# A change to a kernel

A Trainium2 kernel in raw Bass. Each change is traced through the code before it is run; then its result is given, and at the end why.

## The inputs

From the reference program:

~~~python
kernel_name = 'mk_decoder_preln_d2_seqx_r8_9b6d20'
~~~

The reference program's inputs, by name, type and shape:

~~~text
x: float32 [16, 128, 128]
ctx_1024: float32 [16, 77, 128]
mask_SxS2_bk1: bool [128, 77]
L0_attn_Wq: float32 [128, 128]
L0_attn_Wk: float32 [128, 128]
L0_attn_Wv: float32 [128, 128]
L0_attn_Wo: float32 [128, 128]
L0_xattn_W_q: float32 [128, 1024]
L0_xattn_W_k: float32 [128, 1024]
L0_xattn_W_v: float32 [128, 1024]
L0_xattn_W_o: float32 [1024, 128]
L0_ffn_weight: float32 [128, 128]
L0_ffn_bias: float32 [128]
L1_attn_Wg: float32 [128, 128]
L1_attn_bg: float32 [128]
L1_attn_Wv: float32 [128, 128]
L1_attn_bv: float32 [128]
L1_attn_Wd: float32 [128, 128]
L1_attn_bd: float32 [128]
L1_xattn_Wq: float32 [128, 128]
L1_xattn_bq: float32 [128]
L1_xattn_Wk: float32 [128, 128]
L1_xattn_bk: float32 [128]
L1_xattn_Wv: float32 [128, 128]
L1_xattn_bv: float32 [128]
L1_xattn_Wo: float32 [128, 128]
L1_xattn_bo: float32 [128]
L1_ffn_norm_gamma: float32 [128]
L1_ffn_slot_norm_gamma: float32 [128]
L1_ffn_slot_embeds: float32 [8, 64, 128]
L1_ffn_w1: float32 [8, 128, 512]
L1_ffn_b1: float32 [8, 512]
L1_ffn_w2: float32 [8, 512, 128]
L1_ffn_b2: float32 [8, 128]
~~~

## The kernel

This version passes the check below. Parts that the changes do not touch are left out, as marked.

~~~python
from collections import namedtuple
from contextlib import ExitStack
import numpy as np
import concourse.bass as bass
from concourse import mybir
F32, BF16, F16, I32, U8 = (mybir.dt.float32, mybir.dt.bfloat16, mybir.dt.float16, mybir.dt.int32, mybir.dt.uint8)
FP8 = mybir.dt.float8e4
ALU = mybir.AluOpType
ACT = mybir.ActivationFunctionType
AX = mybir.AxisListType
B, S, D = 16, 128, 128
H, DK = 16, 8
HD = 64
C2 = 77
NG, HG = 4, 4
NCH = H * HD // 128
E, SL, HID = 8, 64, 512
NHC = HID // 128
HEADS = (6, 5, 5)
FIRST = (0, 6, 11)
COLS = H * C2
PC = 10
# ... lines 23 to 28 left out
AHEAD = 12
BG, BV, BD, BQ, GAMMA, SGAMMA, BVX, B1 = range(8)
N_ROWS = B1
def wait(eng, sem, value):
    if isinstance(value, int) and value <= 0:
        return
    eng.wait_ge(sem, value)
def inside(k, n):
    return not isinstance(k, int) or 0 <= k < n
def valid(b):
    return inside(b, B)
# ... lines 40 to 48 left out
def Sems(nc, ctx, prefix, names):
    return namedtuple("Sems", names)(*[ctx.enter_context(nc.semaphore(f"{prefix}_{n}")) for n in names.split()])
# ... lines 51 to 64 left out
SCALE_STEPS, RMS_STEPS = 4, 8
def scale_step(dve, m, first, last, step, rms=False):
# ... lines 67 to 70 left out
    var, veps, rstd, tmp, ssq = m.mv[:, cut, 1], m.veps[:, cut], m.rstd[:, cut], m.tmp16[:, cut], m.ssq[:, cut]
# ... lines 72 to 88 left out
def row_scale(dve, m, first, last, rms=False):
    for step in range(RMS_STEPS):
        scale_step(dve, m, first, last, step, rms)
STATS_OF = ("first", "self", "wide", "lin", "scan", "cross")
def row_stats(dve, m, b):
    dve.bn_stats(m.bn[:, b, :], m.x[:, b, :]).then_inc(m.s_stats, 1)
def stats_done(dve, m, stage, n):
    dve.wait_ge(m.s_stats, B * STATS_OF.index(stage) + n)
def normalise(dve, m, out, b, **how):
    return dve.tensor_scalar(out, m.x[:, b, :], m.mv[:, b, 0:1], m.rstd[:, bass.ds(b, 1)], ALU.subtract, ALU.mult, **how)
# ... lines 99 to 104 left out
def load_block(nc, ctx, m, d):
    s = Sems(nc, ctx, "ld", "ident self_w rot ones")
    rows = (d.L1_attn_bg, d.L1_attn_bv, d.L1_attn_bd, d.L1_xattn_bq, d.L1_ffn_norm_gamma, d.L1_ffn_slot_norm_gamma,
# ... lines 108 to 110 left out
        def _(sp):
            for g in range(4):
                sp.dma_start(m.x[:, 4 * g:4 * g + 4, :], d.x[4 * g:4 * g + 4].rearrange("b t f -> t b f")).then_inc(m.s_x[g], 16)
            sp.dma_start(m.headmask[:, :], d.headmask).then_inc(m.s_first, 16)
            sp.dma_start(m.quarter[:, :], d.quarter).then_inc(m.s_first, 16)
            sp.dma_start(m.wo0[:, :], d.L0_attn_Wo).then_inc(m.s_first, 16)
        @block.scalar
        def _(act):
            act.dma_start(m.ident[:, :], d.ident).then_inc(s.ident, 16)
            act.dma_start(m.wqk[:, 0, :], d.L0_attn_Wq).then_inc(s.self_w, 16)
            act.dma_start(m.wqk[:, 1, :], d.L0_attn_Wk).then_inc(s.self_w, 16)
            act.dma_start(m.wv0[:, :], d.L0_attn_Wv).then_inc(m.s_first, 16)
            act.dma_start(m.rope[:, :, :, :], d.rope).then_inc(m.s_first, 16)
            act.wait_ge(s.ones, 1)
            act.activation(m.scrap[:, :], m.ones[:, 0:1], ACT.Exp).then_inc(s.ones, 1)
        @block.gpsimd
        def _(pool):
            pool.memset(m.causal[:, :, :], 0.0).then_inc(m.s_causal, 1)
            pool.wait_ge(m.s_causal, 1)
            pool.affine_select(out=m.causal[:, :, :], in_=m.causal[:, :, :], compare_op=ALU.is_ge, fill=MASKED, base=0,
                               pattern=[[0, HG], [-1, 128]], channel_multiplier=1).then_inc(m.s_causal, 1)
# ... lines 132 to 147 left out
    def loads(sp):
# ... lines 149 to 166 left out
def keys_block(nc, ctx, m):
# ... lines 168 to 170 left out
    with ExitStack() as tmp, nc.Block() as block:
        sb = lambda n, sh, dt: tmp.enter_context(nc.sbuf_tensor(n, sh, dt))
# ... lines 173 to 187 left out
        def _(pe):
# ... lines 189 to 195 left out
            for n in range(6):
                i, half = divmod(n, 2)
# ... lines 198 to 202 left out
            for n in range(8):
                kind, half, odd = n // 4, n // 2 % 2, n % 2
                rows = slice(64 * odd, 64 * odd + 64)
# ... lines 206 to 228 left out
        def _(act):
# ... lines 230 to 234 left out
            act.activation(m.vec[:, :], pW[:, 0:NV], ACT.Copy).then_inc(s.vec_c, 1)
            for n in range(6):
                i, half = divmod(n, 2)
                act.wait_ge(s.turn, n + 1)
                act.activation(wT[:, i, 4 * half:4 * half + 4, :], ps[n % 4][:, :].rearrange("p (c n) -> p c n", c=4),
                               ACT.Copy).then_inc(s.turned, 1)
            for n in range(8):
                kind, half, odd = n // 4, n // 2 % 2, n % 2
                act.wait_ge(s.fold, n + 1)
                own = bass.ds(8 * half + odd, 4, 2)
                act.activation((m.score_w if kind == 0 else m.value_w)[:, own, :], pF[odd][:, :, :], ACT.Copy,
                               scale=float(HD) ** -0.5 if kind == 0 else 1.0).then_inc(s.folded, 1)
            for g in range(B // KB):
                act.wait_ge(s.kT, g + 1)
                act.activation(m.ck[:, 1, KB * g:KB * g + KB, :], ps[g][:, 0:KB * C2].rearrange("p (b k) -> p b k", b=KB),
                               ACT.Copy).then_inc(s.kTc, 1)
            act.wait_ge(s.wt, 1)
            act.activation(m.ffn_wT[:, :], pW[:, 0:128], ACT.Copy).then_inc(s.vec_c, 1)
            act.wait_ge(s.sn_t, 1)
            act.wait_ge(s.prep, 3)
            act.activation(m.snT[:, :], pSn[:, :], ACT.Copy, scale=m.gg[:, 0:1]).then_inc(s.vec_c, 1)
            act.wait_ge(s.bias, 1)
            act.activation(m.cross_bias[:, :], pF[0][:, 0, :], ACT.Copy).then_inc(s.biasc, 1)
# ... lines 258 to 262 left out
        def _(dve):
# ... lines 264 to 268 left out
            link(dve.tensor_scalar(w8[:, 1, :], w_clip[:, 1, :], 0.5, None, ALU.mult, saturate=False))
            link(dve.tensor_copy(w_val[:, 0, :], w8[:, 0, :]))
            link(dve.tensor_scalar(w_val[:, 1, :], w8[:, 1, :], 2.0, None, ALU.mult))
            link(dve.tensor_tensor(w_big[:, :], m.w_raw[:, :], m.w_raw[:, :], ALU.mult))
            link(dve.tensor_scalar(w_big[:, :], w_big[:, :], 128.0 ** 2, None, ALU.is_gt))
            dve.copy_predicated(w_val[:, 0, :], w_big[:, :].bitcast(I32), w_val[:, 1, :]).then_inc(s.prep, 1)
            link(dve.tensor_tensor(slots2[:, :, :], m.slots[:, :, :], m.slots[:, :, :], ALU.mult))
            link(dve.tensor_reduce(ss[:, :], slots2[:, :, :], AX.X, ALU.add))
            link(dve.tensor_scalar(ss[:, :], ss[:, :], 1e-24, None, ALU.max))
            rsqrt_seed(dve, link, rs[:, :], ss[:, :])
            for _ in range(3):
                rsqrt_newton(dve, link, rs[:, :], ss[:, :], t4[:, :])
            link(dve.tensor_scalar(rs[:, :], rs[:, :], float(D) ** 0.5, None, ALU.mult))
            dve.tensor_tensor(slots2[:, :, :], m.slots[:, :, :], rs[:, :].unsqueeze(2).broadcast_to([128, 4, 128]),
                              ALU.mult).then_inc(s.prep, 1)
            dve.wait_ge(s.vec_c, 1)
            dve.tensor_tensor(m.gg[:, :], m.vec[:, GAMMA:GAMMA + 1], m.vec[:, SGAMMA:SGAMMA + 1], ALU.mult).then_inc(s.prep, 1)
            dve.tensor_copy(bv_rows[:, :], m.vec[:, BVX:BVX + 1].broadcast_to([128, 128])).then_inc(s.bvb, 1)
            dve.tensor_scalar(m.half_b[:, 0:1], m.vec[:, BG:BG + 1], 0.5, None, ALU.mult).then_inc(s.bf, 1)
            dve.tensor_scalar(m.half_b[:, 1:2], m.vec[:, BD:BD + 1], 0.5, None, ALU.mult).then_inc(s.bf, 1)
            dve.tensor_scalar(m.half_b[:, 2:3], m.vec[:, BQ:BQ + 1], float(DK) ** -0.5, None, ALU.mult).then_inc(s.bf, 1)
# ... lines 290 to 296 stand in the diff
    PSCALE = 2048.0
    W = 3 * DK + 1
    with ExitStack() as tmp, nc.Block() as block:
        sb = lambda n, sh, dt=F32: tmp.enter_context(nc.sbuf_tensor(f"cross_{n}", sh, dt))
        pb = lambda n, sh, dt=F32: tmp.enter_context(nc.psum_tensor(f"cross_{n}", sh, dt))
        xn, xnT = sb("xn", [128, 2, 128]), sb("xnT", [128, 128])
        qk = sb("qk", [128, 2, 128])
        kmask = sb("kmask", [128, 2, H, C2])
        vx = sb("vx", [128, 3, H, W], BF16)
        vf, vr = sb("vf", [128, 2, H, DK]), sb("vr", [128, H, DK])
        prob = sb("prob", [128, NG, HG, K])
        p1, p2 = sb("p1", [128, NG, HG, 128], F16), sb("p2", [128, NG, HG, 128], F16)
        mx = sb("mx", [128, 2, HG])
        rec = sb("rec", [128, H])
        raw, att, attT = sb("raw", [128, 128]), sb("att", [128, 128]), sb("attT", [128, 128])
        pS = [pb(f"pS{i}", [128, 512]) for i in range(3)]
        pT = [pb(f"pT{i}", [128, HG, 128]) for i in range(2)]
        pX, pO, pY = pb("pX", [128, 4, 128]), pb("pO", [128, 512]), pb("pY", [128, 128])
        XT, Q, V, AT = (pX[:, i, :] for i in range(4))
        SC = lambda v: pS[v % 3][:, 0:HG * K].rearrange("p (a b) -> p a b", a=HG)
        O = pO[:, 0:H * W].rearrange("p (h w) -> p h w", h=H)
        heads = lambda x: x.rearrange("p (h w) -> p h w", h=H)
        N = B + 4
        group = lambda v: 0 <= v < NG * B
        @block.tensor
        def _(pe):
            def score(v):
                if group(v):
                    b, g = divmod(v, NG)
                    wait(pe, s.q, b + 1)
                    wait(pe, s.km, v + 1)
                    wait(pe, s.ex, v - 2)
                    pe.matmul(SC(v), qk[:, b % 2, :], kmask[:, b % 2, HG * g:HG * g + HG, :], start=True, stop=True).then_inc(s.sc, 1)
            def turn(v):
                if group(v):
                    wait(pe, s.ex, v + 1)
                    wait(pe, s.ptc, v - 1)
                    for i in range(HG):
                        ins = pe.transpose(pT[v % 2][0:K, i, :], prob[:, v % NG, i, :], m.ident[:, :])
                    ins.then_inc(s.pt, 1)
            def weigh(v):
                if group(v):
                    b, g = divmod(v, NG)
                    wait(pe, s.ptc, v + 1)
                    if g == 0:
                        wait(pe, s.vx, 4 * b + 5)
                        wait(pe, s.red, 2 * b)
# ... lines 344 to 347 left out
                    ins.then_inc(s.pv, 1)
            pe.wait_ge(s.xn, 1)
            pe.transpose(XT, xn[:, 0, :], m.ident[:, :]).then_inc(s.xt, 1)
# ... lines 351 to 384 left out
        def _(dve):
            def top(v):
                if group(v):
                    wait(dve, s.sc, v + 1)
                    wait(dve, s.ex, v - 1)
                    dve.tensor_reduce(mx[:, v % 2, :], SC(v), AX.X, ALU.max, negate=True).then_inc(s.mx, 1)
            def rest(v):
                if group(v):
                    g = v % NG
                    wait(dve, s.pt1, v + 1)
                    wait(dve, s.pv, v - 3)
                    dve.scalar_tensor_tensor(out=p2[0:K, g, :, :], in0=pT[v % 2][0:K, :, :], scalar=PSCALE,
                                             in1=p1[0:K, g, :, :], op0=ALU.mult, op1=ALU.subtract).then_inc(s.ptc, 1)
# ... lines 398 to 436 left out
        def _(pool):
            def pieces(t):
                value, out = vf[0:K, t % 2, :, :], vx[0:K, t % 3, :, :]
                wait(pool, s.vf, t + 1)
                wait(pool, s.pv, 4 * (t - 2))
                pool.tensor_copy(out[:, :, 0:DK], value).then_inc(s.vx, 1)
                wait(pool, s.vx, 4 * t + 2)
                pool.tensor_tensor(vr[0:K, :, :], value, out[:, :, 0:DK], ALU.subtract).then_inc(s.vx, 1)
                wait(pool, s.vx, 4 * t + 3)
                pool.tensor_copy(out[:, :, DK:2 * DK], vr[0:K, :, :]).then_inc(s.vx, 1)
                wait(pool, s.vx, 4 * t + 4)
                pool.tensor_tensor(out[:, :, 2 * DK:3 * DK], vr[0:K, :, :], out[:, :, DK:2 * DK], ALU.subtract).then_inc(s.vx, 1)
            pool.memset(vx[:, :, :, W - 1:W], 1.0).then_inc(s.vx, 1)
            for t in range(N):
                q = t % 2
                if valid(t - 3):
                    wait(pool, s.red, 2 * (t - 2))
                    wait(pool, s.ot, t - 3)
                    pool.tensor_tensor(heads(att[:, :]), heads(raw[:, :]), rec[:, :].unsqueeze(2).broadcast_to([128, H, DK]),
                                       ALU.mult).then_inc(s.nrm, 1)
                if valid(t):
                    for g in range(NG):
                        own = slice(HG * g, HG * g + HG)
                        wait(pool, s.sc, 4 * (t - 2) + g + 1)
                        pool.tensor_tensor(kmask[:, q, own, :], m.ck[:, 1, t, :].unsqueeze(1).broadcast_to([128, HG, C2]),
                                           m.headmask[:, own].unsqueeze(2).broadcast_to([128, HG, C2]), ALU.mult).then_inc(s.km, 1)
                    pieces(t)
                    wait(pool, s.xn, t + 1)
                    pool.tensor_tensor(m.x[:, t, :], m.x[:, t, :], m.cross_bias[:, :], ALU.add).then_inc(s.xb, 1)
        @block.scalar
        def _(act):
            def expo(v):
                if group(v):
                    wait(act, s.mx, v + 1)
                    wait(act, s.pt, v - 3)
                    for i in range(HG):
                        ins = act.activation(prob[:, v % NG, i, :], SC(v)[:, i, :], ACT.Exp, bias=mx[:, v % 2, i:i + 1])
                    ins.then_inc(s.ex, 1)
            def half(v):
                if group(v):
                    wait(act, s.pt, v + 1)
                    wait(act, s.pv, v - 3)
                    act.activation(p1[0:K, v % NG, :, :], pT[v % 2][0:K, :, :], ACT.Copy, scale=PSCALE).then_inc(s.pt1, 1)
            for t in range(N):
                v = NG * (t - 1)
                if valid(t):
                    wait(act, s.xt, t + 1)
                    wait(act, s.proj, t)
                    act.activation(xnT[:, :], XT, ACT.Copy).then_inc(s.xtc, 1)
                expo(v)
                half(v - 2)
                if valid(t):
                    wait(act, s.proj, t + 1)
                    wait(act, s.sc, 4 * (t - 1))
                    act.activation(qk[:, t % 2, :], Q, ACT.Identity, bias=m.half_b[:, 2:3],
                                   scale=float(DK) ** -0.5).then_inc(s.q, 1)
                expo(v + 1)
                half(v - 1)
                if valid(t):
                    wait(act, s.vp, t + 1)
                    wait(act, s.vx, 4 * (t - 2) + 5)
                    act.activation(vf[0:K, t % 2, :, :], heads(V[0:K, :]), ACT.Copy).then_inc(s.vf, 1)
                expo(v + 2)
                half(v)
                if valid(t - 3):
                    wait(act, s.ot, t - 2)
                    wait(act, s.y, t - 3)
# ... lines 504 to 691 stand in the diff
                if valid(t - 3):
                    wait(pool, s.red, 2 * (t - 2))
# ... lines 694 to 764 stand in the diff
def chunk_pieces(i):
    lo, hi = 128 * i, min(128 * i + 128, B * C2)
    for b in range(lo // C2, (hi - 1) // C2 + 1):
        k0, k1 = max(lo, C2 * b) - C2 * b, min(hi, C2 * b + C2) - C2 * b
        cut = k0 + (k1 - k0) // 16 * 16
        for first, end in ((k0, cut), (cut, k1)):
            if first < end:
                yield b, first, end, C2 * b + first - lo
def stores_until(i):
    return sum(len(list(chunk_pieces(k))) for k in range(i % 2, i + 1, 2))
def last_chunk(b):
    return (C2 * b + C2 - 1) // 128
def values_before(t):
    return 4 + sum(VALUES_IN[:t])
def values_in(t):
    return VALUES_IN[t] if t < len(VALUES_IN) else 0
def wide_attention(nc, ctx, m, d):
    s = Sems(nc, ctx, "wide", "xn xt xtc key_made key_kept key_kept_act value_made value_kept sc mx ex sum rec nrm pt ptc y res zero")
    stored = [ctx.enter_context(nc.semaphore(f"wide_stored{i}")) for i in range(2)]
    loaded = [ctx.enter_context(nc.semaphore(f"wide_loaded{i}")) for i in range(DEEP)]
    mixed_dram = nc.dram_tensor("wide_mixed_hbm", (B, H, C2, 128), F32).ap()
    with ExitStack() as tmp, nc.Block() as block:
        sb = lambda n, sh, dt=F32: tmp.enter_context(nc.sbuf_tensor(f"wide_{n}", sh, dt))
        pb = lambda n, sh, dt=F32: tmp.enter_context(nc.psum_tensor(f"wide_{n}", sh, dt))
        xn, xnT = sb("xn", [128, 2, 128]), sb("xnT", [128, 2, 128])
# ... lines 790 to 792 left out
        prob, probT = sb("prob", [128, 2, PC * 128]), sb("probT", [128, 2, PC, 128])
        mx, sums, rec = sb("mx", [128, 2, H]), sb("sums", [128, 2, H]), sb("rec", [128, 2, H])
        pS = [pb(f"pS{i}", [128, 512]) for i in range(3)]
        pT = [pb(f"pT{i}", [128, 4, 128]) for i in range(2)]
        pK, pV = pb("pK", [128, 512]), pb("pV", [128, 512])
        pX = pb("pX", [128, 4, 128])
        XT, Y = pX[:, 0, :], pX[:, 1, :]
        SC = lambda g: pS[g][:, 0:HEADS[g] * C2].rearrange("p (a b) -> p a b", a=HEADS[g])
        own = lambda g: slice(FIRST[g], FIRST[g] + HEADS[g])
        heads = lambda t, g: prob[:, t % 2, C2 * FIRST[g]:C2 * (FIRST[g] + HEADS[g])].rearrange("p (a b) -> p a b", a=HEADS[g])
        ctxT = m.ck[:, 0, :, :].rearrange("p b k -> p (b k)")
        N = B + 2
# ... lines 805 to 817 left out
        def fold_values(pe, n):
            i, k = divmod(n, 4)
            rows = min(128, B * C2 - 128 * i)
# ... lines 821 to 825 left out
        def keep_keys(dve, n):
            group, h = divmod(n, H)
# ... lines 828 to 835 left out
        def keep_values(act, n):
            i, k = divmod(n, 4)
            rows = min(128, B * C2 - 128 * i)
# ... lines 839 to 844 left out
        def _(sp):
            for i in range(CHUNKS):
# ... lines 847 to 850 left out
                for b in range(B):
                    if last_chunk(b) == i:
# ... lines 853 to 856 left out
                        rows = mixed_dram[b].rearrange("h k f -> (h k) f")
# ... lines 858 to 862 left out
        def _(pe):
            def scores(t, g):
                wait(pe, s.ex, 3 * (t - 1) + g + 1)
                pe.matmul(SC(g), xnT[:, t % 2, :], keys[:, t // GB % 2, t % GB, own(g), :], start=True, stop=False)
                pe.matmul(SC(g), m.ident16[:, :], m.xmask[:, 0:HEADS[g], :], start=False, stop=True).then_inc(s.sc, 1)
            def turn(b, g):
                v = 3 * b + g
                wait(pe, s.nrm, v + 1)
                wait(pe, s.ptc, v - 1)
                lo, hi = PARTS[g]
                for c in range(lo, hi):
                    ins = pe.transpose(pT[v % 2][:, c - lo, :], prob[:, b % 2, 128 * c:128 * c + 128], m.ident[:, :])
                ins.then_inc(s.pt, 1)
# ... lines 876 to 938 left out
        def _(dve):
            def top(t, g):
                wait(dve, s.sc, 3 * t + g + 1)
                wait(dve, s.ex, 3 * (t - 2) + g + 1)
                dve.tensor_reduce(mx[:, t % 2, own(g)], SC(g), AX.X, ALU.max, negate=True).then_inc(s.mx, 1)
# ... lines 944 to 987 left out
        def _(pool):
            for p in range(2):
                pool.memset(prob[:, p, COLS:PC * 128], 0.0).then_inc(s.zero, 1)
            pool.wait_ge(s.zero, 2)
            for t in range(B):
                for g in range(3):
                    wait(pool, s.rec, 3 * t + g + 1)
                    pool.tensor_tensor(heads(t, g), heads(t, g), rec[:, t % 2, own(g)].unsqueeze(2).broadcast_to([128, HEADS[g], C2]),
                                       ALU.mult).then_inc(s.nrm, 1)
        @block.scalar
        def _(act):
            def expo(t, g):
                wait(act, s.mx, 3 * t + g + 1)
                wait(act, s.pt, 3 * (t - 1))
                for j in range(HEADS[g]):
                    h = FIRST[g] + j
                    ins = act.activation(prob[:, t % 2, C2 * h:C2 * h + C2], SC(g)[:, j, :], ACT.Exp, bias=mx[:, t % 2, h:h + 1])
                ins.then_inc(s.ex, 1)
# ... lines 1006 to 1040 left out
def linear_and_scan(nc, ctx, m):
    l = Sems(nc, ctx, "lin", "x8 xb xt xtc y yc yb res")
    s = Sems(nc, ctx, "scan", "xn xt xtc pr thd th inp a h ht res")
    LG, G = 4, 2
    LS, NS = B // LG, B // G
    with ExitStack() as tmp, nc.Block() as block:
        sb = lambda n, sh, dt=F32: tmp.enter_context(nc.sbuf_tensor(f"ls_{n}", sh, dt))
        pb = lambda n, sh: tmp.enter_context(nc.psum_tensor(f"ls_{n}", sh, F32))
        x8, xb, xbT = sb("x8", [128, 2, LG, 128], FP8), sb("xb", [128, 2, LG, 128], BF16), sb("xbT", [128, 2, LG, 128], BF16)
        y16, yb = sb("y16", [128, 2, LG, 128], F16), sb("yb", [128, 2, LG, 128])
        xn, xnT = sb("xn", [128, 2, G, 128]), sb("xnT", [128, 2, G, 128])
# ... lines 1052 to 1124 left out
        def _(pool):
            for t in range(LS):
                q = t % 2
                wait(pool, l.yc, t + 1)
                wait(pool, l.res, t - 1)
                pool.tensor_tensor(yb[:, q, :, :], y16[:, q, :, :], m.ffn_bias[:, :].unsqueeze(1).broadcast_to([128, LG, 128]),
                                   ALU.add).then_inc(l.yb, 1)
            for k in range(NS):
                wait(pool, s.thd, k + 1)
                wait(pool, s.h, k - 1)
                pool.tensor_scalar(a[:, k % 2, :, :], th[:, k % 2, 2, :, :], 0.499, 0.5, ALU.mult, ALU.add).then_inc(s.a, 1)
# ... lines 1136 to 1196 left out
        sb = lambda n, sh, dt=F32: tmp.enter_context(nc.sbuf_tensor(f"rt_{n}", sh, dt))
        pb = lambda n: tmp.enter_context(nc.psum_tensor(f"rt_{n}", [128, 4, 128], F32))
        xn, xnT = sb("xn", [128, 4, 128]), sb("xnT", [128, 2, 128])
# ... lines 1200 to 1206 left out
        N = B + 3
        @block.sync
        def _(sp):
            sp.dma_start(m.b2[:, :, :], d.L1_ffn_b2.partition_broadcast(128)).then_inc(m.s_b2, 16)
            for e in range(2):
                load_expert(sp, m, d, e, e)
# ... lines 1213 to 1278 left out
        def _(pool):
            def body(t, p):
                q = p
                if valid(t):
                    wait(pool, s.rd, t + 1)
                    pool.tensor_tensor(dispT[:, q, :, :], dispT[:, q, :, :], rd[:, q, :].unsqueeze(2).broadcast_to([128, 4, 128]),
                                       ALU.mult).then_inc(s.dn, 1)
            for t in range(B):
                body(t, t % 2)
# ... lines 1288 to 1316 left out
def load_expert(sp, m, d, e, q, first=True, second=True):
# ... lines 1318 to 1321 left out
def experts(nc, ctx, m, d):
# ... lines 1323 to 1325 left out
    with ExitStack() as tmp, nc.Block() as block:
        sb = lambda n, sh, dt=F32: tmp.enter_context(nc.sbuf_tensor(f"ex_{n}", sh, dt))
# ... lines 1328 to 1341 left out
        def _(sp):
            with sp.Fori(1, E // 2) as r:
                for q in range(2):
                    e = 2 * r + q
                    sp.wait_ge(s.h, 8 * (e - 1))
                    load_expert(sp, m, d, e, q, second=False)
                    sp.wait_ge(s.eo, 2 * (e - 1))
                    load_expert(sp, m, d, e, q, first=False)
# ... lines 1350 to 1374 left out
        def _(act):
            def body(e, q, pair):
                if inside(e, E):
                    wait(act, s.eo, 2 * (e - 1))
                    wait(act, s.b1, e + 1)
                    for c in range(NHC):
                        for k in range(2):
                            n = 2 * c + k
                            wait(act, s.h, 8 * e + n + 1)
                            act.activation(hT[:, q, c, 512 * k:512 * k + 512], pH[n % 4][:, :], ACT.Gelu,
                                           bias=b1[:, q, c:c + 1]).then_inc(s.hc, 1)
            run(act, body)
        @block.vector
        def _(dve):
            dve.wait_ge(m.s_b2, 16)
            def body(e, q, pair):
# ... lines 1391 to 1394 left out
                if inside(e1, E):
                    for r in range(2):
                        wait(dve, s.eo, 2 * e1 + r + 1)
                        for i in range(2):
                            rows, own = slice(SL * i, SL * i + SL), slice(SL * q1, SL * q1 + SL)
# ... lines 1400 to 1404 left out
def combine(nc, ctx, m, out):
    s = Sems(nc, ctx, "cb", "rc y res out")
    NC = ES // 128
    with ExitStack() as tmp, nc.Block() as block:
        sb = lambda n, sh, dt=F32: tmp.enter_context(nc.sbuf_tensor(f"cb_{n}", sh, dt))
        pb = lambda n: tmp.enter_context(nc.psum_tensor(f"cb_{n}", [128, 128], F32))
        rc = sb("rc", [128, B])
        res = sb("res", [128, B, 128])
        pY = [pb(f"pY{i}") for i in range(4)]
        @block.tensor
        def _(pe):
            for b in range(B):
                wait(pe, s.res, b - 3)
                for c in range(NC):
                    ins = pe.matmul(pY[b % 4][:, :], m.combT[:, b, c, :], m.eo[:, c, b // 8, b // 2 % 4, b % 2, :],
                                    start=c == 0, stop=c == NC - 1)
                ins.then_inc(s.y, 1)
        @block.vector
        def _(dve):
            dve.reciprocal(rc[:, :], m.comb_sum[:, :]).then_inc(s.rc, 1)
            dve.wait_ge(s.rc, 1)
            for b in range(B):
                dve.wait_ge(s.y, b + 1)
                dve.scalar_tensor_tensor(out=res[:, b, :], in0=pY[b % 4][:, :], scalar=rc[:, b:b + 1], in1=m.x[:, b, :],
                                         op0=ALU.mult, op1=ALU.add).then_inc(s.res, 1)
        @block.sync
        def _(sp):
            for k in range(4):
                sp.wait_ge(s.res, 4 * k + 4)
                sp.dma_start(out[4 * k:4 * k + 4].rearrange("b t f -> t b f"), res[:, 4 * k:4 * k + 4, :]).then_inc(s.out, 16)
            sp.wait_ge(s.out, 64)
def decoder_program(nc, d, out):
    ctx = ExitStack()
    with ctx:
        m = Memory()
        sb = lambda n, sh, dt=F32: ctx.enter_context(nc.sbuf_tensor(n, sh, dt))
        sem = lambda n: ctx.enter_context(nc.semaphore(n))
# ... lines 1442 to 1444 left out
        m.ident, m.ident16, m.ones = sb("ident_s", [128, 128]), sb("ident16", [128, 128], BF16), sb("ones", [128, 4 * C2])
# ... lines 1446 to 1448 left out
        m.half_b, m.gg = sb("half_b", [128, 3]), sb("gg", [128, 1])
# ... lines 1450 to 1452 left out
        m.wq1, m.wv1, m.wo1 = sb("wq1", [128, 128]), sb("wv1", [128, 128]), sb("wo1", [128, 128])
        m.bo1 = sb("bo1", [1, 128])
        m.s_first, m.s_rest, m.s_causal, m.s_link = sem("first_weights"), sem("rest"), sem("causal"), sem("link")
        m.s_x, m.s_stats = [sem(f"x{g}") for g in range(4)], sem("stats")
        m.link_count, m.all_rest = [0], 0
        with ExitStack() as attn:
            sa = lambda n, sh, dt=F32: attn.enter_context(nc.sbuf_tensor(n, sh, dt))
            m.ck = sa("ck", [128, 2, B, C2])
            m.cross_bias = sa("cross_bias", [128, 128])
            m.headmask, m.quarter = sa("headmask_s", [128, H]), sa("quarter_s", [128, HG])
            with ExitStack() as first:
                sf = lambda n, sh, dt=F32: first.enter_context(nc.sbuf_tensor(n, sh, dt))
                m.wqk, m.rope = sf("wqk", [128, 4, 128]), sf("rope_s", [128, 2, 2, 128])
                m.wv0, m.wo0 = sf("wv0", [128, 128]), sf("wo0", [128, 128])
                m.causal, m.xmask = sf("causal", [128, HG, 128], BF16), sf("xmask", [128, max(HEADS), C2], BF16)
                m.score_w, m.value_w = sf("score_w", [128, H, 128]), sf("value_w", [128, H, 128])
                with ExitStack() as raw:
                    sr = lambda n, sh, dt=F32: raw.enter_context(nc.sbuf_tensor(n, sh, dt))
                    m.ctx_raw = sr("ctx_raw", [C2, B, D])
                    m.vec_rows = sr("vec_rows", [N_ROWS + E * NHC, 128])
                    m.w_raw, m.mask8 = sr("ffn_w_raw", [128, 128]), sr("mask8", [128, C2], U8)
                    m.wk_wide, m.wk_narrow, m.bk_row = sr("wk_wide", [128, H * HD]), sr("wk_narrow", [128, 128]), sr("bk_row", [1, 128])
                    m.wq_wide, m.wv_wide = sr("wq_wide", [128, H * HD]), sr("wv_wide", [128, H * HD])
# ... lines 1476 to 1482 stand in the diff
            cross_attention(nc, ctx, m)
        m.combT, m.comb_sum = sb("combT", [128, B, ES // 128, 128]), sb("comb_sum", [128, B])
        m.slotsT = sb("slotsT", [128, E, B, SL])
        m.w1, m.w2, m.b2 = sb("w1", [128, 2, HID]), sb("w2", [128, 2, NHC, 128]), sb("b2", [128, E, 128])
        m.s_w1, m.s_w2, m.s_b2 = [sem("w1a"), sem("w1b")], [sem("w2a"), sem("w2b")], sem("b2")
        route(nc, ctx, m, d)
        m.eo = sb("eo", [128, E // 2, 2, 4, 2, 128])
        experts(nc, ctx, m, d)
        combine(nc, ctx, m, out)
def shape_constants():
    inv = (1.0 / np.float32(10000.0) ** (np.arange(0, DK, 2, dtype=np.float32) / np.float32(DK))).astype(np.float32)
    theta = (np.arange(S, dtype=np.float32)[:, None] * inv[None, :]).astype(np.float32)
    cos = np.repeat(np.cos(theta), 2, axis=-1).T
    sin = np.repeat(np.sin(theta), 2, axis=-1).T
    scale = np.float32(1.0) / np.sqrt(np.float32(DK))
    rope = np.empty((D, 2, 2, S), np.float32)
    for i, table in enumerate((cos, sin)):
        rope[:, i, 0] = np.tile(table, (H, 1)) * scale
        rope[:, i, 1] = np.tile(table, (H, 1))
    headmask = np.arange(D)[:, None] // DK == np.arange(H)[None, :]
    quarter = np.arange(D)[:, None] // DK % HG == np.arange(HG)[None, :]
    return {"ident": np.eye(128, dtype=np.float32), "rope": rope, "headmask": headmask.astype(np.float32),
            "quarter": quarter.astype(np.float32)}
# ... lines 1506 to 1525 left out
~~~

## The check

Each version is built for the chip and then run in the instruction-level simulator with its race detector on. The run must end, and the outputs must be finite and agree with the reference within bounds. A version can fail by a data race, a semaphore race, a deadlock, NaN or inf, wrong values, a read of memory that it has not written, or a refusal by the build. The simulator fills memory that was never written with NaN and refuses most reads of bytes that still belong to an earlier tile.

## Change 1, to the kernel above

~~~diff
--- before.py
+++ after.py
@@ -290,7 +290,7 @@
             for i in range(max(HEADS)):
                 dve.tensor_scalar(m.xmask[:, i, :], m.mask8[:, :], MASKED, None, ALU.mult).then_inc(s.bf, 1)
             dve.wait_ge(s.bf, 3 + max(HEADS))
-            row_scale(dve, m, AHEAD, B)
+            row_scale(dve, m, B // 2, B)
 def cross_attention(nc, ctx, m):
     s = Sems(nc, ctx, "cross", "xn xt xtc proj q km vp vf vx sc mx ex pt pt1 ptc pv red nrm ot otc y res xb")
     K = C2
@@ -504,188 +504,155 @@
                     act.activation(attT[:, :], AT, ACT.Copy).then_inc(s.otc, 1)
                 expo(v + 3)
                 half(v + 1)
-def quarter_attention(nc, ctx, m, name, K, cross, loads=None):
-    s = Sems(nc, ctx, name, "xn xt xtc proj q km vp vf vx sc mx ex pt pt1 ptc pv red nrm ot otc y yc res "
-             + ("xb" if cross else "rope"))
-    wv, wo = (m.wv1, m.wo1) if cross else (m.wv0, m.wo0)
+def self_attention(nc, ctx, m, loads):
+    s = Sems(nc, ctx, "self", "xn xt xtc proj q km vp vf vx sc mx ex pt pt1 ptc pv red nrm ot otc y yc res rope")
     PSCALE = 2048.0
     W = 3 * DK + 1
     with ExitStack() as tmp, nc.Block() as block:
-        sb = lambda n, sh, dt=F32: tmp.enter_context(nc.sbuf_tensor(f"{name}_{n}", sh, dt))
-        pb = lambda n, sh, dt=F32: tmp.enter_context(nc.psum_tensor(f"{name}_{n}", sh, dt))
+        sb = lambda n, sh, dt=F32: tmp.enter_context(nc.sbuf_tensor(f"self_{n}", sh, dt))
+        pb = lambda n, sh, dt=F32: tmp.enter_context(nc.psum_tensor(f"self_{n}", sh, dt))
         xn, xnT = sb("xn", [128, 2, 128]), sb("xnT", [128, 2, 128])
         rot = sb("rot", [128, 2, 2, 128])
         qk = sb("qk", [128, 2, 2, 128])
-        kmask = sb("kmask", [128, 2, HG, K])
+        kmask = sb("kmask", [128, 2, HG, S])
         vx = sb("vx", [128, 3, H, W], BF16)
         vf, vr = sb("vf", [128, 2, H, DK]), sb("vr", [128, H, DK])
-        prob = sb("prob", [128, NG, HG, K])
+        prob = sb("prob", [128, NG, HG, S])
         p1, p2 = sb("p1", [128, NG, HG, 128], F16), sb("p2", [128, NG, HG, 128], F16)
-        mx = sb("mx", [128, 2, HG])
+        mx = sb("mx", [128, NG, HG])
         rec = sb("rec", [128, H])
         raw, att, attT, y = sb("raw", [128, 128]), sb("att", [128, 128]), sb("attT", [128, 128]), sb("y", [128, 2, 128])
-        pS = [pb(f"pS{i}", [128, 512]) for i in range(3)]
+        pS = [pb(f"pS{i}", [128, HG, S]) for i in range(3)]
         pT = [pb(f"pT{i}", [128, HG, 128]) for i in range(2)]
         pP, pX, pO = pb("pP", [128, 4, 128]), pb("pX", [128, 4, 128]), pb("pO", [128, 512])
         XT, V, AT, Y = (pX[:, i, :] for i in range(4))
-        SC = lambda v: pS[v % 3][:, 0:HG * K].rearrange("p (a b) -> p a b", a=HG)
+        SC = lambda v: pS[v % 3][:, :, :]
         O = pO[:, 0:H * W].rearrange("p (h w) -> p h w", h=H)
         heads = lambda x: x.rearrange("p (h w) -> p h w", h=H)
-        N = B + 4
-        group = lambda v: 0 <= v < NG * B
+        N = B + 6
         @block.tensor
         def _(pe):
             pe.wait_ge(m.s_causal, 2)
-            def score(v):
-                b, g = divmod(v, NG)
-                rows = slice(32 * g, 32 * g + 32)
+            def scores(b, k):
+                if not valid(b):
+                    return
+                first = NG * b + 2 * k
                 wait(pe, s.q, b + 1)
                 wait(pe, s.km, b + 1)
-                wait(pe, s.ex, v - 2)
-                return pe.matmul(SC(v), qk[rows, b % 2, 0, :], kmask[rows, b % 2, :, :], start=True, stop=cross)
-            def scores(v):
-                if not group(v):
-                    return
-                if cross:
-                    score(v).then_inc(s.sc, 1)
-                elif v % 2 == 0:
-                    score(v)
-                    score(v + 1)
-                    for u in (v, v + 1):
-                        pe.matmul(SC(u), m.ident16[:, :], m.causal[:, :, :], start=False, stop=True).then_inc(s.sc, 1)
-            def turn(v):
-                if group(v):
+                wait(pe, s.ex, first - 1)
+                for v in (first, first + 1):
+                    rows = slice(32 * (v % NG), 32 * (v % NG) + 32)
+                    pe.matmul(SC(v), qk[rows, b % 2, 0, :], kmask[rows, b % 2, :, :], start=True, stop=False)
+                for v in (first, first + 1):
+                    pe.matmul(SC(v), m.ident16[:, :], m.causal[:, :, :], start=False, stop=True).then_inc(s.sc, 1)
+            def turn(b, g):
+                if valid(b):
+                    v = NG * b + g
                     wait(pe, s.ex, v + 1)
                     wait(pe, s.ptc, v - 1)
                     for i in range(HG):
-                        ins = pe.transpose(pT[v % 2][0:K, i, :], prob[:, v % NG, i, :], m.ident[:, :])
+                        ins = pe.transpose(pT[v % 2][:, i, :], prob[:, g, i, :], m.ident[:, :])
                     ins.then_inc(s.pt, 1)
-            def weigh(v):
-                if group(v):
-                    b, g = divmod(v, NG)
-                    wait(pe, s.ptc, v + 1)
+            def weigh(b, g):
+                if valid(b):
+                    wait(pe, s.ptc, NG * b + g + 1)
                     if g == 0:
                         wait(pe, s.vx, 4 * b + 5)
                         wait(pe, s.red, 2 * b)
                     for i in range(HG):
                         h = HG * g + i
-                        pe.matmul(O[:, h, :], p1[0:K, g, i, :], vx[0:K, b % 3, h, :], start=True, stop=False)
-                        ins = pe.matmul(O[:, h, :], p2[0:K, g, i, :], vx[0:K, b % 3, h, :], start=False, stop=True)
+                        pe.matmul(O[:, h, :], p1[:, g, i, :], vx[:, b % 3, h, :], start=True, stop=False)
+                        ins = pe.matmul(O[:, h, :], p2[:, g, i, :], vx[:, b % 3, h, :], start=False, stop=True)
                     ins.then_inc(s.pv, 1)
-            pe.wait_ge(s.xn, 1)
-            pe.transpose(XT, xn[:, 0, :], m.ident[:, :]).then_inc(s.xt, 1)
             for t in range(N):
-                v = NG * (t - 1)
-                scores(v)
-                turn(v - 2)
-                weigh(v - 4)
+                turn(t - 3, 3)
+                scores(t - 2, 1)
+                if valid(t - 4):
+                    wait(pe, s.nrm, t - 3)
+                    wait(pe, s.vf, min(t, B))
+                    pe.transpose(AT, att[:, :], m.ident[:, :]).then_inc(s.ot, 1)
+                weigh(t - 3, 0)
+                turn(t - 2, 0)
+                weigh(t - 3, 1)
+                if valid(t - 4):
+                    wait(pe, s.otc, t - 3)
+                    pe.matmul(Y, attT[:, :], m.wo0[:, :], start=True, stop=True).then_inc(s.y, 1)
+                weigh(t - 3, 2)
+                turn(t - 2, 1)
+                weigh(t - 3, 3)
+                if valid(t):
+                    wait(pe, s.xn, t + 1)
+                    wait(pe, s.vf, t)
+                    wait(pe, s.yc, t - 3)
+                    pe.transpose(XT, xn[:, t % 2, :], m.ident[:, :]).then_inc(s.xt, 1)
+                scores(t - 1, 0)
                 if valid(t):
                     wait(pe, s.xtc, t + 1)
-                    if cross:
-                        wait(pe, s.q, t)
-                        pe.matmul(pP[:, 0, :], m.wq1[:, :], xnT[:, t % 2, :], start=True, stop=True).then_inc(s.proj, 1)
-                    else:
-                        wait(pe, s.rope, 2 * t)
-                        for i in range(4):
-                            ins = pe.matmul(pP[:, i, :], m.wqk[:, i, :], xnT[:, t % 2, :], start=True, stop=True)
-                        ins.then_inc(s.proj, 1)
-                scores(v + 1)
-                turn(v - 1)
-                weigh(v - 3)
-                if valid(t):
-                    wait(pe, s.yc, t - 3)
-                    pe.matmul(V[0:K, :], m.ck[:, 0, t, :] if cross else xnT[:, t % 2, :], wv[:, :],
-                              start=True, stop=True).then_inc(s.vp, 1)
-                scores(v + 2)
-                turn(v)
-                weigh(v - 2)
-                if valid(t - 3):
-                    wait(pe, s.nrm, t - 2)
-                    wait(pe, s.vf, min(t + 1, B))
-                    wait(pe, s.yc, t - 3)
-                    pe.transpose(AT, att[:, :], m.ident[:, :]).then_inc(s.ot, 1)
-                scores(v + 3)
-                turn(v + 1)
-                weigh(v - 1)
-                if valid(t - 3):
-                    wait(pe, s.otc, t - 2)
-                    pe.matmul(Y, attT[:, :], wo[:, :], start=True, stop=True).then_inc(s.y, 1)
-                if valid(t + 1):
-                    wait(pe, s.xn, t + 2)
-                    wait(pe, s.vf, t + 1)
-                    pe.transpose(XT, xn[:, (t + 1) % 2, :], m.ident[:, :]).then_inc(s.xt, 1)
+                    wait(pe, s.rope, 2 * t)
+                    for i in range(4):
+                        ins = pe.matmul(pP[:, i, :], m.wqk[:, i, :], xnT[:, t % 2, :], start=True, stop=True)
+                    ins.then_inc(s.proj, 1)
+                    pe.matmul(V, xnT[:, t % 2, :], m.wv0[:, :], start=True, stop=True).then_inc(s.vp, 1)
+                turn(t - 2, 2)
         @block.vector
         def _(dve):
-            def top(v):
-                if group(v):
+            def top(b, g):
+                if valid(b):
+                    v = NG * b + g
                     wait(dve, s.sc, v + 1)
-                    wait(dve, s.ex, v - 1)
-                    dve.tensor_reduce(mx[:, v % 2, :], SC(v), AX.X, ALU.max, negate=True).then_inc(s.mx, 1)
-            def rest(v):
-                if group(v):
-                    g = v % NG
+                    wait(dve, s.ex, v - 3)
+                    dve.tensor_reduce(mx[:, g, :], SC(v), AX.X, ALU.max, negate=True).then_inc(s.mx, 1)
+            def rest(b, g):
+                if valid(b):
+                    v = NG * b + g
                     wait(dve, s.pt1, v + 1)
                     wait(dve, s.pv, v - 3)
-                    dve.scalar_tensor_tensor(out=p2[0:K, g, :, :], in0=pT[v % 2][0:K, :, :], scalar=PSCALE,
-                                             in1=p1[0:K, g, :, :], op0=ALU.mult, op1=ALU.subtract).then_inc(s.ptc, 1)
-            normalise(dve, m, xn[:, 0, :], 0).then_inc(s.xn, 1)
+                    dve.scalar_tensor_tensor(out=p2[:, g, :, :], in0=pT[v % 2][:, :, :], scalar=PSCALE, in1=p1[:, g, :, :],
+                                             op0=ALU.mult, op1=ALU.subtract).then_inc(s.ptc, 1)
             for t in range(N):
-                v = NG * (t - 1)
-                if t == B:
-                    stats_done(dve, m, name, AHEAD)
+                if valid(t):
+                    wait(dve, s.xt, t - 1)
+                    normalise(dve, m, xn[:, t % 2, :], t).then_inc(s.xn, 1)
+                top(t - 2, 3)
+                rest(t - 2, 0)
+                if t == 2:
+                    for step in range(2):
+                        scale_step(dve, m, 4, B, step)
+                top(t - 1, 0)
+                rest(t - 2, 1)
+                top(t - 1, 1)
                 if valid(t - 3):
                     wait(dve, s.pv, 4 * (t - 2))
                     wait(dve, s.nrm, t - 3)
                     dve.reciprocal(rec[:, :], O[:, :, W - 1]).then_inc(s.red, 1)
                     dve.tensor_reduce(heads(raw[:, :]), O[:, :, 0:3 * DK].rearrange("p h (j w) -> p h w j", j=3), AX.X,
                                       ALU.add).then_inc(s.red, 1)
-                top(v)
-                rest(v - 3)
-                top(v + 1)
-                if valid(t) and not cross:
+                if valid(t):
                     wait(dve, s.proj, t + 1)
                     wait(dve, s.q, t)
                     dve.tensor_tensor(rot[:, 0, :, :], pP[:, 0:2, :], m.rope[:, 0, :, :], ALU.mult).then_inc(s.rope, 1)
                     dve.tensor_tensor(rot[:, 1, :, :], pP[:, 2:4, :], m.rope[:, 1, :, :], ALU.mult).then_inc(s.rope, 1)
-                if t == 0 and not cross:
+                if t == 0:
                     first_stats(dve, m, 4, B)
-                rest(v - 2)
-                if t == 1:
-                    for step in range(2):
-                        scale_step(dve, m, B // 2 if cross else 4, B, step)
-                top(v + 2)
-                if valid(t + 1):
-                    wait(dve, s.xt, t)
-                    normalise(dve, m, xn[:, (t + 1) % 2, :], t + 1).then_inc(s.xn, 1)
-                rest(v - 1)
-                top(v + 3)
-                if valid(t - 4):
-                    wait(dve, s.res, t - 3)
-                    row_stats(dve, m, t - 4)
-                rest(v)
-                if t == 1:
+                if t == 2:
                     for step in range(2, SCALE_STEPS):
-                        scale_step(dve, m, B // 2 if cross else 4, B, step)
-                if t == B:
-                    row_scale(dve, m, 0, AHEAD, rms=cross)
-            stats_done(dve, m, name, B)
-        if loads is not None:
-            @block.sync
-            def _(sp):
-                loads(sp)
+                        scale_step(dve, m, 4, B, step)
+                rest(t - 2, 2)
+                top(t - 1, 2)
+                rest(t - 2, 3)
+                if valid(t - 5):
+                    wait(dve, s.res, t - 4)
+                    row_stats(dve, m, t - 5)
+                if B // 2 + 5 <= t < B // 2 + 5 + SCALE_STEPS:
+                    if t == B // 2 + 5:
+                        stats_done(dve, m, "self", B // 2)
+                    scale_step(dve, m, 0, B // 2, t - B // 2 - 5)
+            stats_done(dve, m, "self", B)
+        @block.sync
+        def _(sp):
+            loads(sp)
         @block.gpsimd
         def _(pool):
-            def pieces(t):
-                value, out = vf[0:K, t % 2, :, :], vx[0:K, t % 3, :, :]
-                wait(pool, s.vf, t + 1)
-                wait(pool, s.pv, 4 * (t - 2))
-                pool.tensor_copy(out[:, :, 0:DK], value).then_inc(s.vx, 1)
-                wait(pool, s.vx, 4 * t + 2)
-                pool.tensor_tensor(vr[0:K, :, :], value, out[:, :, 0:DK], ALU.subtract).then_inc(s.vx, 1)
-                wait(pool, s.vx, 4 * t + 3)
-                pool.tensor_copy(out[:, :, DK:2 * DK], vr[0:K, :, :]).then_inc(s.vx, 1)
-                wait(pool, s.vx, 4 * t + 4)
-                pool.tensor_tensor(out[:, :, 2 * DK:3 * DK], vr[0:K, :, :], out[:, :, DK:2 * DK], ALU.subtract).then_inc(s.vx, 1)
             pool.memset(vx[:, :, :, W - 1:W], 1.0).then_inc(s.vx, 1)
             for t in range(N):
                 q = t % 2
@@ -694,71 +661,67 @@
                     wait(pool, s.ot, t - 3)
                     pool.tensor_tensor(heads(att[:, :]), heads(raw[:, :]), rec[:, :].unsqueeze(2).broadcast_to([128, H, DK]),
                                        ALU.mult).then_inc(s.nrm, 1)
+                if valid(t):
+                    wait(pool, s.rope, 2 * t + 2)
+                    wait(pool, s.sc, 4 * (t - 1))
+                    pool.tensor_tensor(qk[:, q, :, :], rot[:, 0, :, :], rot[:, 1, :, :], ALU.add).then_inc(s.q, 1)
+                    wait(pool, s.q, t + 1)
+                    pool.tensor_tensor(kmask[:, q, :, :], qk[:, q, 1, :].unsqueeze(1).broadcast_to([128, HG, S]),
+                                       m.quarter[:, :].unsqueeze(2).broadcast_to([128, HG, S]), ALU.mult).then_inc(s.km, 1)
+                    value, out = vf[:, q, :, :], vx[:, t % 3, :, :]
+                    wait(pool, s.vf, t + 1)
+                    wait(pool, s.pv, 4 * (t - 2))
+                    pool.tensor_copy(out[:, :, 0:DK], value).then_inc(s.vx, 1)
+                    wait(pool, s.vx, 4 * t + 2)
+                    pool.tensor_tensor(vr[:, :, :], value, out[:, :, 0:DK], ALU.subtract).then_inc(s.vx, 1)
+                    wait(pool, s.vx, 4 * t + 3)
+                    pool.tensor_copy(out[:, :, DK:2 * DK], vr[:, :, :]).then_inc(s.vx, 1)
+                    wait(pool, s.vx, 4 * t + 4)
+                    pool.tensor_tensor(out[:, :, 2 * DK:3 * DK], vr[:, :, :], out[:, :, DK:2 * DK], ALU.subtract).then_inc(s.vx, 1)
                 if valid(t - 4):
                     wait(pool, s.yc, t - 3)
                     pool.tensor_tensor(m.x[:, t - 4, :], m.x[:, t - 4, :], y[:, q, :], ALU.add).then_inc(s.res, 1)
-                if valid(t):
-                    if cross:
-                        k = m.ck[:, 1, t, :]
-                    else:
-                        wait(pool, s.rope, 2 * t + 2)
-                        wait(pool, s.sc, 4 * (t - 1))
-                        pool.tensor_tensor(qk[:, q, :, :], rot[:, 0, :, :], rot[:, 1, :, :], ALU.add).then_inc(s.q, 1)
-                        wait(pool, s.q, t + 1)
-                        k = qk[:, q, 1, :]
-                    wait(pool, s.sc, 4 * (t - 1))
-                    pool.tensor_tensor(kmask[:, q, :, :], k.unsqueeze(1).broadcast_to([128, HG, K]),
-                                       m.quarter[:, :].unsqueeze(2).broadcast_to([128, HG, K]), ALU.mult).then_inc(s.km, 1)
-                    pieces(t)
-                    if cross:
-                        wait(pool, s.xn, t + 1)
-                        pool.tensor_tensor(m.x[:, t, :], m.x[:, t, :], m.cross_bias[:, :], ALU.add).then_inc(s.xb, 1)
         @block.scalar
         def _(act):
-            def expo(v):
-                if group(v):
+            def expo(b, g):
+                if valid(b):
+                    v = NG * b + g
                     wait(act, s.mx, v + 1)
                     wait(act, s.pt, v - 3)
                     for i in range(HG):
-                        ins = act.activation(prob[:, v % NG, i, :], SC(v)[:, i, :], ACT.Exp, bias=mx[:, v % 2, i:i + 1])
+                        ins = act.activation(prob[:, g, i, :], SC(v)[:, i, :], ACT.Exp, bias=mx[:, g, i:i + 1])
                     ins.then_inc(s.ex, 1)
-            def half(v):
-                if group(v):
+            def half(b, g):
+                if valid(b):
+                    v = NG * b + g
                     wait(act, s.pt, v + 1)
                     wait(act, s.pv, v - 3)
-                    act.activation(p1[0:K, v % NG, :, :], pT[v % 2][0:K, :, :], ACT.Copy, scale=PSCALE).then_inc(s.pt1, 1)
-            for t in range(N + 1):
-                v = NG * (t - 1)
+                    act.activation(p1[:, g, :, :], pT[v % 2][:, :, :], ACT.Copy, scale=PSCALE).then_inc(s.pt1, 1)
+            for t in range(N):
+                half(t - 2, 0)
                 if valid(t):
                     wait(act, s.xt, t + 1)
                     wait(act, s.vp, t - 1)
                     act.activation(xnT[:, t % 2, :], XT, ACT.Copy).then_inc(s.xtc, 1)
-                if valid(t - 4):
-                    wait(act, s.y, t - 3)
-                    wait(act, s.xt, min(t + 1, B))
-                    wait(act, s.res, t - 5)
-                    act.activation(y[:, t % 2, :], Y, ACT.Copy).then_inc(s.yc, 1)
-                expo(v)
-                half(v - 2)
-                if valid(t) and cross:
-                    wait(act, s.proj, t + 1)
-                    wait(act, s.sc, 4 * (t - 1))
-                    act.activation(qk[:, t % 2, 0, :], pP[:, 0, :], ACT.Identity, bias=m.half_b[:, 2:3],
-                                   scale=float(DK) ** -0.5).then_inc(s.q, 1)
-                expo(v + 1)
-                half(v - 1)
+                half(t - 2, 1)
+                expo(t - 2, 3)
+                expo(t - 1, 0)
                 if valid(t):
                     wait(act, s.vp, t + 1)
                     wait(act, s.vx, 4 * (t - 2) + 5)
-                    act.activation(vf[0:K, t % 2, :, :], heads(V[0:K, :]), ACT.Copy).then_inc(s.vf, 1)
-                expo(v + 2)
-                half(v)
+                    act.activation(vf[:, t % 2, :, :], heads(V), ACT.Copy).then_inc(s.vf, 1)
+                half(t - 2, 2)
+                half(t - 2, 3)
+                expo(t - 1, 1)
                 if valid(t - 3):
                     wait(act, s.ot, t - 2)
                     wait(act, s.y, t - 3)
                     act.activation(attT[:, :], AT, ACT.Copy).then_inc(s.otc, 1)
-                expo(v + 3)
-                half(v + 1)
+                expo(t - 1, 2)
+                if valid(t - 3):
+                    wait(act, s.y, t - 2)
+                    wait(act, s.res, t - 4)
+                    act.activation(y[:, (t - 3) % 2, :], Y, ACT.Copy).then_inc(s.yc, 1)
 CHUNKS = (B * C2 + 127) // 128
 VALUES_IN = (4, 3, 3, 3, 3, 3, 2, 3, 3, 2, 2, 2, 2, 1)
 DEEP = 4
@@ -1476,7 +1439,7 @@
                     m.wo_wide = sr("wo_wide", [128, NCH, 128])
                     m.slots = sr("slots", [128, 4, 128])
                     loads = load_block(nc, ctx, m, d)
-                    quarter_attention(nc, ctx, m, "self", S, False, loads)
+                    self_attention(nc, ctx, m, loads)
                     keys_block(nc, ctx, m)
                 wide_attention(nc, ctx, m, d)
             linear_and_scan(nc, ctx, m)
~~~

### Trace

1. Hunks in order.
 - `row_scale(dve, m, AHEAD, B)` in `keys_block` becomes `B // 2, B`, touching m.mv, m.veps and m.rstd.
 - `quarter_attention` becomes `self_attention`. `mx` grows to 4 slots, N becomes B + 6 = 22, the loops of PE, DVE, Pool and ACT are reordered, and the `y` copy and residual add move.
 - The waits change around pX, one PSUM bank holding XT, V, AT and Y.
 - Scaling of rows 0 to 7 moves into trips 13 to 16.
 - The call site is renamed.

2. Row statistics. At t = 13, `row_stats(dve, m, t - 5)` issues row 8, and then `stats_done(dve, m, "self", B // 2)` waits for 16 + 8. Rows 0 to 7 are scaled at t = 13 to 16 with steps 0 to 3, and rows 8 to 15 in `keys_block`, after `stats_done(dve, m, "self", B)`. Normalise in trips 13 to 15 reads columns 13 to 15, disjoint from 0 to 7. The t == 2 steps cover rows 4 to 15, and row 4 is first normalised at t = 4. The insides of `scale_step` are left out. The split covers all 16 rows once.

3. Score banks. pS has 3 banks, indexed v % 3. For k = 0, first = 4b and the wait is ex >= 4b - 1; the second matmul reuses bank v - 3 = 4b - 2, which needs exactly ex 4b - 1. For k = 1, the wait ex >= 4b + 1 covers the reuse of v = 4b. Both close. The `mx` slot g was last read by expo v - 4, and `wait(dve, s.ex, v - 3)` covers it.

4. Could the reordering deadlock? Take a middle trip t.
 - DVE's `top(t - 1, 2)` needs `scores(t - 1, 1)` from PE trip t + 1, which follows `turn(t - 2, 3)`.
 - That turn needs ex from `expo(t - 2, 3)` (ACT trip t) and ptc 4(t-2) + 2 (`rest(t - 2, 1)`), both earlier.
 - The scores need ex 4(t-1) + 1, from `expo(t - 1, 0)`, earlier on ACT.
 - ACT's `attT` in trip t needs AT(t-3) from PE trip t + 1. It asks nrm t - 2 and vf t + 1, both from trip t.
 - `y` then needs Y(t-3), behind `weigh(t - 2, 0)`, `turn(t - 1, 0)` (ptc from `rest(t - 2, 2)`) and `weigh(t - 2, 1)`.
 None of these depends on something behind its own waiter. Trip 0 starts with normalise, XT, xnT, proj and V. No cycle appears.

5. Other buffers.
 - pT: `wait(pe, s.ptc, v - 1)` says rest(v-2) is done, which itself waited on pt1, so both readers have finished.
 - pO: `wait(pe, s.red, 2 * b)` guards the first weigh.
 - pP: `wait(pe, s.rope, 2 * t)` guards the projection.
 - qk and kmask: `wait(pool, s.sc, 4 * (t - 1))` covers the readers of slot t - 2.
 - y: ACT writes slot (t-3) % 2 after res t - 4, and Pool reads slot t % 2 for row t - 4 after yc t - 3; the parities agree.
 - prob: pt v - 3 covers the turn of v - 4. All close.

6. Bank pX. PE writes AT(t-4), Y(t-4), XT(t) and V(t) in trip t; ACT reads each. The Trainium skill's PSUM page says TensorE writing and ScalarE reading one bank × quadrant at once is a collision even at disjoint columns, so each PE write needs the previous read finished.
 - Y waits `wait(pe, s.otc, t - 3)`, so attT(t-4) is done.
 - XT waits vf t and yc t - 3, so y(t-4) is done.
 - V follows `wait(pe, s.xtc, t + 1)`.
 - AT waits `wait(pe, s.nrm, t - 3)` and `wait(pe, s.vf, min(t, B))`. The removed code also had `wait(pe, s.yc, t - 3)` before AT; it is gone here.

7. Does AT need that wait? For t = 5 to 16, XT(t-1) in the previous trip already waited for y(t-5). From t = 17 the previous trip contains no XT, so another chain must be found.
 - t = 17: AT(13) against the read y(12), ACT trip 15. PE's `turn(14, 3)` earlier in trip 17 waits ex 60 from `expo(14, 3)` in ACT trip 16, behind y(12). ScalarE's queue is strict FIFO, so this closes.
 - t = 18: AT(14) against y(13), ACT trip 16. `turn(15, 3)` waits ex 64, from ACT trip 17. It closes the same way.
 - t = 19: AT(15) against y(14), the last operation of ACT trip 17. `turn(16, 3)` and `scores(17, 1)` are invalid and wait for nothing.

8. The t = 19 case, chain by chain. After Y(14) in PE trip 18, PE waits for ptc 63 and 64, then nrm 16 and vf 16.
 - ptc 63 and 64 come from `rest(15, 2)` and `rest(15, 3)`, behind `half(15, 2)` and `half(15, 3)` of ACT trip 17. Both halves precede y(14) in that trip.
 - nrm 16 comes from Pool trip 18, which asks red 32 and ot 15. Before it Pool ran res(13) in trip 17, asking yc 14, so only y(13).
 - red 32 comes from DVE trip 18, which asked pv 64 and nrm 15. DVE's latest res wait before it is `row_stats(12)` in trip 17, asking res 13.
 - vf 16 was met at ACT trip 15.
 The read y(14) raises yc to 15. Nothing PE waits for before AT(15) implies yc 15; Pool's wait for it, in res(14), stands after the nrm increment in trip 18.

9. Timing of that pair. y(14) starts once Y(14) has landed and res 13 is reached. Meanwhile PE runs `weigh(15, 2)` and `weigh(15, 3)`, DVE reduces O and Pool multiplies before AT(15), so overlap would be unlikely in time. It is still an ACT read and a PE write in one bank with no ordering semaphore. Y(15) later waits otc 16, which is behind y(14), so only AT(15) is exposed.

10. Weighing. Values, shapes, banks (3 + 2 + 3 = 8) and progress hold. The one fault is the removed yc wait before AT, whose replacement through XT or turn runs out at the last batch. A detector that asks for ordering over a whole bank should report it. One that judges by addresses or actual overlap would let it through. The forecast is a data race in bank pX, between y(14) on ACT and the AT(15) transpose on PE.

Verdict before the run: it fails with a data race (chance of passing: 37 in 100).

### Result

The version failed with a data race.

~~~text
PsumBankConflict: PSUM bank conflict (core 0): PE WRITE(self_pX) and the earlier Activation READ(self_pX) both use PSUM bank 6, partitions 0-31, and nothing orders them: the earlier instruction is Activation instruction #388 and engine PE is only synchronized with Activation instructions through #387.
Prior Instruction I-3330 : ACT Activation wait:S[self_res]>=13 out=[dt.float32@self_y_set:[[256, 128], [1, 128]]] in=[dt.float32@self_pX_set+384:[[512, 128], [1, 128]], 0, 1, 0] func=ActivationFunctionType.Copy  update:S[self_yc]++1
Current Instruction I-1599 :  PE Matmult wait:S[self_vf]>=16 out=[dt.float32@self_pX_set+256:[[512, 128], [1, 128]]] in=[dt.float32@ident_s_set:[[128, 128], [1, 128]], dt.float32@self_att_set:[[128, 128], [1, 128]]] start_tensor_calc=True stop_tensor_calc=True is_transpose=True tile_size=(128, 128) tile_position=(0, 0)  update:S[self_ot]++1
~~~

## Trying a fix

Step 8 found this fault. Activation #388, with `S[self_res]>=13`, is the read y(14) at `self_pX_set+384`. The PE transpose with `S[self_vf]>=16` is AT(15) at offset 256. PE is synchronized only through #387, so `yc` 15 must be awaited at t = 19.

~~~diff
--- before.py
+++ after.py
@@ -570,4 +570,5 @@
                 if valid(t - 4):
                     wait(pe, s.nrm, t - 3)
+                    wait(pe, s.yc, t - 4)
                     wait(pe, s.vf, min(t, B))
                     pe.transpose(AT, att[:, :], m.ident[:, :]).then_inc(s.ot, 1)
~~~

AT(t-4) now waits for `yc` t - 4, which y(t-5) raises; at t = 19 that is 15. The read y(t-5) needs only Y(t-5) from PE trip t - 1 and an older `res`, so no cycle appears. A count of t - 3 would deadlock, since y(t-4) follows AT(t-4). No memory is added. The remaining risk is a fault in the later blocks, whose row scaling was redistributed and which rests partly on left-out lines. Chance of passing: 88 in 100.

The patched version passed the check.

The run confirms that the ordered pair passes the check; the patched version was not run on a chip. The wait cures the fault and gives up only the overlap of AT(15) with y(14); through t = 18 other waits already order the pair. "needs only Y(t-5)" is false: ACT's queue also puts y(t-5) behind `expo(t - 3, 2)`, whose scores PE issues in trip t - 1, so no cycle follows. No other printed place needs mending.

## Why change 1 failed

The deciding rule comes from the Trainium skill's PSUM page and is what the checker enforces: two engines that use one bank × quadrant must be ordered, whatever columns they touch. Before the change, `wait(pe, s.yc, t - 3)` stood directly before the AT transpose and protected it at every batch, the last included. By that page a real overlap would collide on a chip; whether one occurs was not run.

The trace in hindsight. The forecast was right. Steps 7 and 8 decided it: they followed the removed `yc` wait to the last batch, where the XT and turn waits that had stood in for it are no longer issued. The result settles the doubt of step 10: the checker goes by bank and 32-partition quadrant, not by address. The overlap timing in step 9 was not measured. Step 2 left the insides of `scale_step` open, but the patched version passed with the new row split in place, and no second fault showed.

To carry over. When a reordering drops a wait between two engines that use one PSUM bank × quadrant, check the last trips by hand: another instruction whose wait carried the order may no longer be issued there.
